# A change to a kernel

A Trainium2 kernel in raw Bass. Each change is traced through the code before it is run; then its result is given, and at the end why.

## The inputs

From the reference program:

~~~python
kernel_name = 'mk_decoder_preln_d4_seqx_r8_3357f6'
~~~

The reference program's inputs, by name, type and shape:

~~~text
x: float32 [8, 128, 128]
ctx_1024: float32 [8, 128, 128]
mask_BxSxS2_bf0: bool [8, 128, 128]
L0_attn_Wq: float32 [128, 1024]
L0_attn_Wkv: float32 [128, 64]
L0_attn_null_kv: float32 [64]
L0_attn_Wout: float32 [1024, 128]
L0_xattn_Wk: float32 [128, 128]
L0_xattn_bk: float32 [128]
L0_xattn_Wq: float32 [128, 128]
L0_xattn_bq: float32 [128]
L0_xattn_Wv: float32 [128, 128]
L0_xattn_bv: float32 [128]
L0_xattn_W1: float32 [128, 512]
L0_xattn_b1: float32 [512]
L0_xattn_W2: float32 [512, 128]
L0_xattn_b2: float32 [128]
L0_ffn_w_gate: float32 [512, 128]
L0_ffn_w_up: float32 [512, 128]
L0_ffn_w_down: float32 [128, 512]
L1_attn_in_proj_w: float32 [644, 128]
L1_attn_conv_w: float32 [384, 4]
L1_attn_conv_b: float32 [384]
L1_attn_init_states: float32 [4, 64, 64]
L1_attn_dt_bias: float32 [4]
L1_attn_A_log: float32 [4]
L1_attn_D: float32 [4]
L1_attn_norm_w: float32 [256]
L1_attn_out_proj_w: float32 [128, 256]
L1_xattn_wq_w: float32 [128, 128]
L1_xattn_wq_b: float32 [128]
L1_xattn_wk_w: float32 [128, 128]
L1_xattn_wk_b: float32 [128]
L1_xattn_wv_w: float32 [128, 128]
L1_xattn_wv_b: float32 [128]
L1_xattn_wo_w: float32 [128, 128]
L1_xattn_wo_b: float32 [128]
L1_ffn_router_scale: float32 [128]
L1_ffn_router_w: float32 [128, 8]
L1_ffn_gating_w: float32 [8, 2, 256, 128]
L1_ffn_linear_w: float32 [8, 256, 128]
L1_ffn_per_expert_scale: float32 [8]
L2_attn_Wq: float32 [128, 768]
L2_attn_Wk: float32 [128, 768]
L2_attn_Wv: float32 [128, 1536]
L2_attn_Wg: float32 [128, 1536]
L2_attn_Wo: float32 [1536, 128]
L2_attn_conv_q: float32 [768, 4]
L2_attn_conv_k: float32 [768, 4]
L2_attn_conv_v: float32 [1536, 4]
L2_attn_Wgk: float32 [128, 12]
L2_attn_Wb: float32 [128, 12]
L2_attn_b_b: float32 [12]
L2_attn_A_log: float32 [12]
L2_attn_dt_bias: float32 [12]
L2_attn_g_norm_weight: float32 [128]
L2_xattn_w_q: float32 [128, 128]
L2_xattn_b_q: float32 [128]
L2_xattn_w_k: float32 [128, 128]
L2_xattn_b_k: float32 [128]
L2_xattn_w_v: float32 [128, 128]
L2_xattn_b_v: float32 [128]
L2_xattn_w_o: float32 [128, 128]
L2_xattn_b_o: float32 [128]
L2_ffn_router_w: float32 [64, 128]
L2_ffn_correction_bias: float32 [64]
L2_ffn_up_w: float32 [64, 128, 64]
L2_ffn_down_w: float32 [64, 64, 128]
L2_ffn_shared_up_w: float32 [128, 256]
L2_ffn_shared_down_w: float32 [256, 128]
L3_attn_w_r: float32 [128, 128]
L3_attn_w_k: float32 [128, 128]
L3_attn_w_v: float32 [128, 128]
L3_attn_w_g: float32 [128, 128]
L3_attn_w_o: float32 [128, 128]
L3_attn_time_maa_k: float32 [128]
L3_attn_time_maa_v: float32 [128]
L3_attn_time_maa_r: float32 [128]
L3_attn_time_maa_g: float32 [128]
L3_attn_time_decay: float32 [16]
L3_attn_time_faaaa: float32 [16]
L3_attn_ln_g: float32 [128]
L3_attn_ln_b: float32 [128]
L3_xattn_Wq: float32 [128, 128]
L3_xattn_Wk: float32 [128, 128]
L3_xattn_Wv: float32 [128, 128]
L3_xattn_Wo: float32 [128, 128]
L3_ffn_W1: float32 [8, 128, 512]
L3_ffn_b1: float32 [8, 512]
L3_ffn_W2: float32 [8, 512, 128]
L3_ffn_b2: float32 [8, 128]
L3_ffn_Wr: float32 [128, 8]
L3_ffn_br: float32 [8]
~~~

## The kernel

This version passes the check below. Parts that the changes do not touch are left out, as marked.

~~~python
import numpy as np
import concourse.bass as bass
from concourse import mybir
F32 = mybir.dt.float32
BF16 = mybir.dt.bfloat16
U8 = mybir.dt.uint8
ALU = mybir.AluOpType
ACT = mybir.ActivationFunctionType
X = mybir.AxisListType.X
B, T, D = 8, 128, 128
H, HD = 16, 8
TOK = B * T
HALF = 512
# ... lines 14 to 34 left out
class Stage:
    def __init__(self, nc, name):
        self.nc, self.name = nc, name
        self.scope = nc.cleanup_on_exit()
    def __enter__(self):
        self.scope.__enter__()
        return self
    def __exit__(self, *exc):
        self.scope.__exit__(*exc)
    def sb(self, name, shape, dtype=F32):
        return self.nc.alloc_sbuf_tensor(f"{self.name}_{name}", shape, dtype)
    def sem(self, name):
        return self.nc.alloc_semaphore(f"{self.name}_{name}")
class Pack:
    def __init__(self, tile, places, loaded):
        self.tile, self.places, self.loaded = tile, places, loaded
# ... lines 51 to 62 left out
def layer_norm(nc, g, st, loads, awaited):
    norm = Norm(nc, g, st, name="first_")
    with nc.Block() as block:
        @block.sync
        def _(sp):
            start_loads(sp, loads, awaited)
        @block.vector
        def _(dve):
            for half in range(2):
                norm.take_moments(dve, half)
            for half in range(2):
                norm.scale(dve, half)
        @block.gpsimd
        def _(pool):
            for half in range(2):
                norm.invert(pool, half)
        @block.tensor
        def _(pe):
            for half in range(2):
                norm.turn(pe, half, g.bank[half])
        @block.scalar
        def _(act):
            for half in range(2):
                norm.keep(act, half, g.bank[half])
def start_loads(sp, loads, awaited):
    for pack, source in loads:
# ... lines 89 to 123 stand in the diff
                    nc.vector.tensor_copy(g.corner_bf[part, :], g.ident[part, part])
                nc.vector.tensor_copy(g.causal_bf[:, 0, :], g.const["neg_causal"])
                nc.vector.tensor_copy(g.shifted_bf[:, 0, :], g.const["neg_shifted"])
                nc.vector.tensor_reduce(g.in_group[:], g.const["head"].rearrange("p (i r) -> p r i", r=4), X, ALU.add)
            @block.gpsimd
            def _(pool):
                nc.gpsimd.memset(g.norm_scratch[4][:], -0.5)
class Norm:
    def __init__(self, nc, g, st, ahead=False, name="norm_"):
        self.nc, self.g = nc, g
        name = "ahead_" if ahead else name
        (self.var_ready, self.rstd_ready, self.h_ready, self.turned, self.hT_kept) = (
            st.sem(name + s) for s in ("var_ready", "rstd_ready", "h_ready", "turned", "hT_kept"))
# ... lines 137 to 145 left out
    def take_moments(self, dve, half, eps=1e-5):
# ... lines 147 to 172 left out
    def turn(self, pe, half, bank):
        if half < self.kept:
            return
        for j in range(4):
            if half >= self.scaled:
                pe.wait_ge(self.h_ready, 4 * (half - self.scaled) + j + 1)
            last = self.nc.tensor.transpose(bank[:, j * T:(j + 1) * T], self.g.h[:, 4 * half + j, :], self.g.ident)
        last.then_inc(self.turned, 1)
    def await_turned(self, engine, half):
        if half >= self.kept:
            engine.wait_ge(self.turned, half + 1 - self.kept)
    def keep(self, act, half, bank):
# ... lines 185 to 187 left out
        self.nc.scalar.activation(self.g.hT[:, half * HALF:(half + 1) * HALF], bank[:], ACT.Copy).then_inc(self.hT_kept, 1)
# ... lines 189 to 191 left out
def multi_query_attention(nc, g, w, st):
    NH, DH, Q = 16, 64, 4
    UNITS = B * NH // Q
    SCALE = DH ** -0.5
    W = T + 2
# ... lines 197 to 200 left out
    p, pT, oT = st.sb("p", [T, 4, Q, W]), st.sb("pT", [T, 3, Q * T]), st.sb("oT", [128, 4, 2 * T])
    (made, kept_act, kept_dve, null_ready, null_done, scored, shifted, exped, inverted, normed, turned, pT_kept_act,
     pT_kept_dve, mixed, oT_kept, projected, added) = (
        st.sem(s) for s in ("made", "kept_act", "kept_dve", "null_ready", "null_done", "scored", "shifted", "exped",
# ... lines 205 to 211 stand in the diff
    BY_ACT = (0, 2, 3, 5, 8, 10, 13, 15, 17, 19)
    BY_DVE = (1, 4, 6, 7, 9, 11, 12, 14, 16, 18, 20, 21)
# ... lines 214 to 219 stand in the diff
        else:
            engine.wait_ge(kept_dve, BY_DVE.index(i) + 1)
    def await_pT(engine, m):
        engine.wait_ge(pT_kept_dve if m % 2 else pT_kept_act, m // 2 + 1)
    def queries(i):
        j, half = (Q0.index(i), 0) if i in Q0 else (Q1.index(i), 1)
        return qT[:, j, half * HALF:(half + 1) * HALF]
# ... lines 227 to 231 left out
    with nc.Block() as block:
        @block.sync
        def _(sp):
            start_loads(sp, st.loads, [])
        @block.gpsimd
        def _(pool):
            nc.gpsimd.memset(causal[:, T:W], 0.0)
            nc.gpsimd.tensor_copy(causal[:, 0:T], g.causal_bf[:, 0, :]).then_inc(null_ready, 1)
            pool.wait_ge(w.loaded, 16)
            nc.gpsimd.tensor_tensor(kvT[:, :, T], bc(w["null2"][:, 0], 1, B), bc(w["null2"][:, 1], 1, B), ALU.add)
            nc.gpsimd.tensor_tensor(kvT[:, :, T + 1], bc(w["null2"][:, 0], 1, B), bc(w["null2"][:, 1], 1, B), ALU.add)
            nc.gpsimd.tensor_tensor(null_wide[:], bc(w["null2"][:, 0], 1, T), bc(w["null2"][:, 1], 1, T),
                                    ALU.add).then_inc(null_ready, 1)
            norm.invert(pool, 0)
            norm.invert(pool, 1)
            for m in range(UNITS):
                pool.wait_ge(inverted, m + 1)
                nc.gpsimd.tensor_tensor(p[:, m % 4, :, 0:T], p[:, m % 4, :, 0:T], bc(inv[:, m % 4, :], 2, T),
                                        ALU.mult).then_inc(normed, 1)
                if m == 25:
                    ahead.invert(pool, 0)
        @block.tensor
        def _(pe):
            def make(i, lhsT, half):
                if i >= 4:
                    await_kept(pe, i - 4)
                nc.tensor.matmul(part(i)[:], lhsT, g.hT[:, half * HALF:(half + 1) * HALF], start=True, stop=True).then_inc(made, 1)
# ... lines 259 to 268 left out
            def scores(s):
# ... lines 270 to 280 left out
                if s >= 3:
                    pe.wait_ge(exped, s - 2)
# ... lines 283 to 292 left out
            def turn(m):
# ... lines 294 to 296 left out
                for i in range(Q):
                    last = nc.tensor.transpose(tps[:, i * T:(i + 1) * T], p[:, m % 4, i, 0:T], g.ident)
                last.then_inc(turned, 1)
            def mix(m):
                await_pT(pe, m)
# ... lines 302 to 320 stand in the diff
            pe.wait_ge(w.loaded, 16)
            pe.wait_ge(null_ready, 2)
            for j in range(NH // 2):
# ... lines 324 to 339 left out
            scores(1)
            make_queries(Q0[7])
            make(KV1, w["wkv2"], 1)
# ... lines 343 to 350 stand in the diff
                if 0 <= s - 4 < UNITS:
                    mix(s - 4)
                if s - 2 < UNITS:
                    turn(s - 2)
# ... lines 355 to 360 stand in the diff
                act.wait_ge(norm.turned, half + 1)
                nc.scalar.activation(g.hT[:, half * HALF:(half + 1) * HALF], part(3 * half)[:], ACT.Copy).then_inc(kept_act, 1)
            def keep_queries(i):
                act.wait_ge(made, MADE.index(i) + 1)
                nc.scalar.activation(queries(i), part(i)[:], ACT.Copy).then_inc(kept_act, 1)
            def weigh(s):
                act.wait_ge(shifted, s + 1)
                if s >= 4:
                    act.wait_ge(turned, s - 3)
# ... lines 370 to 376 left out
                last.then_inc(exped, 1)
            def keep_turned(m):
                act.wait_ge(turned, m + 1)
                if m >= 3:
                    act.wait_ge(mixed, m - 2)
                nc.scalar.activation(pT[:, m % 3, :], tps[:], ACT.Copy).then_inc(pT_kept_act, 1)
# ... lines 383 to 394 left out
            for s in range(2, UNITS + 2):
                if s < UNITS:
                    weigh(s)
                if s % 2 == 0:
# ... lines 399 to 404 stand in the diff
                dve.wait_ge(made, MADE.index(i) + 1)
                nc.vector.tensor_copy(keys(half), rows_of(part(i)[:], 4)).then_inc(kept_dve, 1)
            def keep_queries(i):
# ... lines 408 to 418 left out
            def invert(m):
                dve.wait_ge(exped, m + 1)
                nc.vector.reciprocal(inv[:, m % 4, :], sums[:, m % 4, :]).then_inc(inverted, 1)
            def keep_turned(m):
                dve.wait_ge(turned, m + 1)
                if m >= 3:
                    dve.wait_ge(mixed, m - 2)
                nc.vector.tensor_copy(pT[:, m % 3, :], tps[:]).then_inc(pT_kept_dve, 1)
            def keep_mixed(m):
                dve.wait_ge(mixed, m + 1)
                if m >= 4:
                    dve.wait_ge(projected, (m - 4) // 2 + 1)
# ... lines 431 to 437 stand in the diff
            norm.scale(dve, 1)
            keep_keys(KV0, 0)
            dve.wait_ge(null_done, 1)
# ... lines 441 to 457 left out
            for s in range(2, UNITS + 6):
                if s % 2 == 1 and 0 <= s - 7:
                    add((s - 7) // 2)
                if s % 2 == 0 and 0 <= s - 3 < UNITS:
                    keep_turned(s - 3)
                if s < UNITS:
                    find_shift(s)
                if 2 <= s - 1 < UNITS:
                    invert(s - 1)
                if 0 <= s - 4 < UNITS:
# ... lines 468 to 471 left out
                if s == 29:
                    dve.wait_ge(norm.turned, 2)
                    ahead.scale(dve, 0)
    g.norm_scaled, g.norm_kept = 1, 1
def small_head_attention(nc, g, w, st, scale, keys_from, shared_mask=None, per_sequence=False, out_weight=None):
# ... lines 477 to 479 left out
    FIRST = HALF // 2 if split else HALF
# ... lines 481 to 484 left out
    shift, kT, minus = st.sb("shift", [128, 4]), st.sb("kT", [128, HALF]), st.sb("minus", [128, 4, T])
    slots = values[:].rearrange("p b (j s) (t d) -> p (b j) (s t) d", s=2, d=HD)[:, :, 0::5, :]
    counters = values[:].rearrange("p b (j s) d -> p (b j) (s d)", s=2)[:, :, 2 * HD::4 * HD + 1]
    qT, oT = st.sb("qT", [128, TOK]), st.sb("oT", [128, TOK])
# ... lines 489 to 491 left out
    (cleared, shift_ready, minus_ready, places_ready, mask_ready, copies_ready, mask_made, mask_kept, q_made, q_kept, k_made, k_made_too, k_kept, k_kept_by_dve, k_kept_too,
     kT_kept, v_made, v_kept, biased, scored, topped, top_turned, topT_kept, flipped, exped, mixed, raw_kept, turned,
     normed, o_turned, oT_kept, projected, added) = (
        st.sem(s) for s in ("cleared", "shift_ready", "minus_ready", "places_ready", "mask_ready", "copies_ready", "mask_made", "mask_kept", "q_made",
# ... lines 496 to 498 left out
    bank = g.bank
# ... lines 500 to 509 left out
    turned_bank, out_bank = bank[4], bank[5][:, 0:D]
# ... lines 511 to 515 left out
    with nc.Block() as block:
        @block.sync
        def _(sp):
            start_loads(sp, st.loads, [])
        @block.gpsimd
        def _(pool):
# ... lines 522 to 529 left out
            pool.wait_ge(w.loaded, 16)
# ... lines 531 to 562 left out
        def _(pe):
# ... lines 564 to 595 left out
            def scores(n):
# ... lines 597 to 608 left out
                if n >= 4:
                    pe.wait_ge(oT_kept, n - 3)
# ... lines 611 to 631 left out
            def flip_scores(n):
# ... lines 633 to 638 left out
                if n >= 1:
                    pe.wait_ge(exped, G * n)
                if n >= 2:
                    pe.wait_ge(normed, n - 1)
                if n >= 4 and out_weight is not None:
                    pe.wait_ge(added, n - 3)
# ... lines 645 to 664 left out
            def mix_values(n):
                pe.wait_ge(exped, G * (n + 1))
# ... lines 667 to 675 left out
            def turn_out(n):
# ... lines 677 to 679 left out
                if n >= 1:
                    pe.wait_ge(oT_kept, n)
                nc.tensor.transpose(o_bank, o[:].rearrange("p m s d -> p (m s d)"), g.ident).then_inc(o_turned, 1)
            def turn_top(n):
                pe.wait_ge(topped, G * (n + 1))
                nc.tensor.transpose(top_bank, top[:], g.ident).then_inc(top_turned, 1)
            def project(n):
                pe.wait_ge(oT_kept, n + 1)
                if n + 3 < B:
                    pe.wait_ge(exped, G * (n + 3) + 2)
                if n >= 1:
                    pe.wait_ge(added, n)
                nc.tensor.matmul(out_bank, oT[:, n * T:(n + 1) * T], out_weight, start=True, stop=True).then_inc(projected, 1)
            def turn_mixed(n):
                pe.wait_ge(raw_kept, n + 1)
                if n + 1 < B:
                    pe.wait_ge(exped, G * (n + 1) + 1)
# ... lines 697 to 700 left out
                last.then_inc(turned, 1)
            pe.wait_ge(w.loaded, 16)
# ... lines 703 to 873 left out
def attention_with_mlp(nc, g, w, st):
    NJ = 4
    bank = g.bank
    oT, hid = small_head_attention(nc, g, w, st, 1.0, g.hT, shared_mask=g.shifted_bf[:, 0, :])
# ... lines 878 to 882 left out
        def _(pool):
            ahead.invert(pool, 0)
        @block.tensor
        def _(pe):
            for m in range(2 * NJ):
                j, half = m % NJ, m // NJ
                if m >= 6:
                    pe.wait_ge(kept, m - 5)
                if m == 5:
                    ternary.average(pe, bank[7])
                nc.tensor.matmul(bank[m % 6][:], w["w1"][:, j * 128:(j + 1) * 128],
                                 oT[:, half * HALF:(half + 1) * HALF], start=True, stop=True).then_inc(up, 1)
            for b in range(B):
                if b % 4 == 0:
                    pe.wait_ge(kept, NJ * (b // 4 + 1))
                if b == 4:
                    pe.wait_ge(ternary.unit_ready, 1)
                for j in range(NJ):
                    last = nc.tensor.matmul(bank[6 + b // 4][:, (b % 4) * D:(b % 4 + 1) * D],
                                            hid[:, j, b * T:(b + 1) * T], w["w2"][:, j * D:(j + 1) * D],
                                            start=(j == 0), stop=(j == NJ - 1))
                if b % 4 == 3:
                    last.then_inc(down, 1)
        @block.scalar
        def _(act):
            for m in range(2 * NJ):
                j, half = m % NJ, m // NJ
                act.wait_ge(up, m + 1)
                nc.scalar.activation(hid[:, j, half * HALF:(half + 1) * HALF], bank[m % 6][:], ACT.Gelu,
                                     bias=w["b1"][:, j:j + 1]).then_inc(kept, 1)
        @block.vector
        def _(dve):
            def add(half):
                b = slice(4 * half, 4 * half + 4)
                dve.wait_ge(down, half + 1)
                nc.vector.tensor_tensor(g.x[:, b, :], g.x[:, b, :], rows_of(bank[6 + half][:], 4), ALU.add)
            ternary.sum_rows(dve)
            nc.vector.tensor_tensor(g.x[:], g.x[:], bc(w["b2"], 1, B), ALU.add)
            ternary.round_weights(dve, bank[7])
            dve.drain()
            add(0)
            dve.drain()
            ahead.take_moments(dve, 0)
            add(1)
# ... lines 927 to 956 left out
class SoftmaxRouter:
    E = 8
    def __init__(self, nc, g, w, st):
        self.nc, self.g, self.w = nc, g, w
        E = self.E
# ... lines 962 to 964 left out
        self.made, self.centered, self.exped, self.routed, self.combine_turned, self.combT_kept, self.biases = (
            st.sem(s) for s in ("made", "centered", "exped", "routed", "combine_turned", "combT_kept", "biases"))
# ... lines 967 to 993 left out
        for half in range(2):
# ... lines 995 to 1020 left out
        for half in range(2):
            b = slice(4 * half, 4 * half + 4)
            self.nc.vector.tensor_tensor(self.g.x[:, b, :], self.g.x[:, b, :], rows_of(self.g.bank[6 + half][:], 4), ALU.add)
class RenormedRouter:
    E = 8
    def __init__(self, nc, g, w, st):
        self.nc, self.g, self.w = nc, g, w
        E = self.E
# ... lines 1029 to 1033 left out
        self.power_set, self.squared, self.rms_ready, self.router_ready, self.made, self.centered, self.exped = (
            st.sem(s) for s in ("power_set", "squared", "rms_ready", "router_ready", "made", "centered", "exped"))
# ... lines 1036 to 1090 left out
class GroupedRouter:
    E, G, SCALE = 64, 8, 2.5
    def __init__(self, nc, g, w, st):
        self.nc, self.g, self.w = nc, g, w
        E, G = self.E, self.G
# ... lines 1096 to 1180 left out
def many_experts(nc, g, w, st):
    SHARED, TILES, AHEAD, BATCH, RING = 2, 32, 20, 4, 3
    PER_HALF = SHARED + TILES
    UNITS = 2 * PER_HALF
    norm, route = Norm(nc, g, st), GroupedRouter(nc, g, w, st)
    bank = g.bank
# ... lines 1187 to 1190 left out
    shares = nc.dram_tensor("L2_ffn_shares", (route.E, 2, HALF), F32).ap()
    (hidden, relued, squared, weighed, summed, y_kept, y_turned, share_turned, share_kept, share_written) = (
        st.sem(s) for s in ("hidden", "relued", "squared", "weighed", "summed", "y_kept", "y_turned", "share_turned",
                            "share_kept", "share_written"))
# ... lines 1195 to 1197 left out
        half, j = k // PER_HALF, k % PER_HALF
        return half, j < SHARED, (TILES + j if j < SHARED else j - SHARED)
    def weighed_before(k):
        half, j = k // PER_HALF, k % PER_HALF
        return TILES * half + max(j - SHARED, 0)
    with nc.Block() as block:
        @block.sync
        def _(sp):
# ... lines 1206 to 1208 left out
            def load_shares(m):
# ... lines 1210 to 1212 left out
                source = shares[2 * BATCH * q:2 * BATCH * (q + 1), half, :].rearrange("(j e) t -> e j t", e=2)
# ... lines 1214 to 1226 left out
        def _(pool):
            norm.invert(pool, 0)
            norm.invert(pool, 1)
        @block.tensor
        def _(pe):
# ... lines 1232 to 1257 left out
            pe.wait_ge(w.loaded, 16)
# ... lines 1259 to 1281 left out
        def _(act):
# ... lines 1283 to 1290 left out
            def keep_shares(half):
                act.wait_ge(share_turned, half + 1)
                nc.scalar.activation(shareT[:, half, :], bank[6 + half][0:route.E, :], ACT.Copy).then_inc(share_kept, 1)
            def keep_outputs(half):
                act.wait_ge(summed, PER_HALF * (half + 1))
                act.wait_ge(share_written, 32)
                nc.scalar.activation(yT[:, half, :], out[half][:], ACT.Copy).then_inc(y_kept, 1)
# ... lines 1298 to 1313 left out
        def _(dve):
# ... lines 1315 to 1326 left out
            dve.wait_ge(w.loaded, 16)
# ... lines 1328 to 1349 left out
def gated_experts(nc, g, w, st):
    E, TILES = 8, 2
    norm, route = Norm(nc, g, st), RenormedRouter(nc, g, w, st)
    bank = g.bank
    act_out, aT = st.sb("act_out", [128, 2, TILES, HALF]), st.sb("aT", [128, 2, TILES, HALF])
    hidden, activated, gated, summed, added = (st.sem(s) for s in ("hidden", "activated", "gated", "summed", "added"))
    up, out = bank[0:4], bank[4:6]
    UNITS = 2 * E
    def unit(m):
        return m // E, m % E, m % 2
    with nc.Block() as block:
        @block.sync
        def _(sp):
            start_loads(sp, st.loads, [])
        @block.gpsimd
        def _(pool):
            norm.invert(pool, 0)
            norm.invert(pool, 1)
            route.gpsimd(pool)
        @block.tensor
        def _(pe):
# ... lines 1371 to 1379 left out
            def project_down(m):
                half, ex, u = unit(m)
                pe.wait_ge(gated, TILES * (m + 1))
                if m >= 2:
                    pe.wait_ge(added, m - 1)
# ... lines 1385 to 1390 left out
            pe.wait_ge(w.loaded, 16)
# ... lines 1392 to 1402 left out
        def _(act):
            norm.keep(act, 0, bank[6])
            for m in range(UNITS):
                half, ex, u = unit(m)
                if m == 1:
                    norm.keep(act, 1, out[0])
                if m == 2:
                    route.scalar(act)
                for j in range(TILES):
                    act.wait_ge(hidden, 2 * TILES * m + j + 1)
                    if m >= 2:
                        act.wait_ge(gated, TILES * (m - 2) + j + 1)
                    nc.scalar.activation(act_out[:, u, j, :], up[j][:], ACT.Gelu_apprx_tanh).then_inc(activated, 1)
        @block.vector
        def _(dve):
# ... lines 1418 to 1426 left out
            def weigh(m):
# ... lines 1428 to 1435 left out
                last.then_inc(added, 1)
# ... lines 1437 to 1447 left out
def wide_experts(nc, g, w, st):
    E, TILES = 8, 4
    norm, route = Norm(nc, g, st), SoftmaxRouter(nc, g, w, st)
    bank = g.bank
    rows, shift = g.bias_rows, st.sb("shift", [128, E * TILES])
    aT = st.sb("aT", [128, 2, TILES, HALF])
    rows_turned, shift_kept, hidden, activated, summed, added = (
        st.sem(s) for s in ("rows_turned", "shift_kept", "hidden", "activated", "summed", "added"))
    up, out = bank[0:4], bank[4:6]
    UNITS, LATE = 2 * E, 3
    def unit(m):
        return m // E, m % E, m % 2
    with nc.Block() as block:
        @block.gpsimd
        def _(pool):
            norm.invert(pool, 0)
            norm.invert(pool, 1)
        @block.tensor
        def _(pe):
# ... lines 1467 to 1474 left out
            def project_down(m):
                half, ex, u = unit(m)
                pe.wait_ge(activated, TILES * (m + 1))
                if m >= 2:
                    pe.wait_ge(added, m - 1)
# ... lines 1480 to 1485 left out
            pe.wait_ge(w.loaded, 16)
            pe.wait_ge(g.bias_loaded, 16)
            nc.tensor.transpose(bank[6][:, 0:E * TILES], rows, g.ident[0:E * TILES, 0:E * TILES]).then_inc(rows_turned, 1)
# ... lines 1489 to 1503 left out
        def _(act):
            act.wait_ge(rows_turned, 1)
            nc.scalar.activation(shift[:], bank[6][:, 0:E * TILES], ACT.Copy).then_inc(shift_kept, 1)
            act.wait_ge(shift_kept, 1)
            norm.keep(act, 0, out[0])
            norm.keep(act, 1, out[1])
            for m in range(UNITS):
                half, ex, u = unit(m)
                if m == 1:
                    route.scalar(act)
                if m >= 2:
                    act.wait_ge(summed, m - 1)
                for j in range(TILES):
                    act.wait_ge(hidden, TILES * m + j + 1)
                    nc.scalar.activation(aT[:, u, j, :], up[j][:], ACT.Gelu,
                                         bias=shift[:, TILES * ex + j:TILES * ex + j + 1]).then_inc(activated, 1)
                if m == LATE + 1:
                    route.keep_weights(act)
        @block.vector
        def _(dve):
            def weigh(m):
                half, ex, u = unit(m)
                dve.wait_ge(summed, m + 1)
                dve.drain()
                for b in range(4):
                    seq = 4 * half + b
                    last = nc.vector.scalar_tensor_tensor(g.x[:, seq, :], out[u][:, b * D:(b + 1) * D],
                                                          route.combine[:, seq, ex:ex + 1], g.x[:, seq, :],
                                                          ALU.mult, ALU.add)
                last.then_inc(added, 1)
            norm.take_moments(dve, 0)
            norm.take_moments(dve, 1)
            norm.scale(dve, 0)
            norm.scale(dve, 1)
            route.vector(dve)
            for m in range(UNITS):
                weigh(m)
                if m == LATE:
                    dve.drain()
                    route.add_biases(dve)
def ternary_ffn(nc, g, w, st):
    INNER, PAIRS = HALF, B // 2
    bank, wq, unit = g.bank, g.ternary_wq, g.ternary_unit
# ... lines 1547 to 1551 left out
    prodf, prodq = st.sb("prodf", [T, 2, INNER]), st.sb("prodq", [T, 2, INNER], BF16)
    peak2, inv2, out_scale = (st.sb(s, [T, B]) for s in ("peak2", "inv2", "out_scale"))
    prodT, table = st.sb("prodT", [128, 2, 4, T], BF16), st.sb("table", [T, 1])
    quantised, h_turned, hqT_kept, hidden, silu_ready, prod_ready, inverted, scaled, rounded, prod_turned, prodT_kept, made, added = (
        st.sem(s) for s in ("quantised", "h_turned", "hqT_kept", "hidden", "silu_ready", "prod_ready", "inverted", "scaled",
                            "rounded", "prod_turned", "prodT_kept", "made", "added"))
    gate, up, tps, out = bank[0:2], bank[2:4], g.bank_bf[4:6], bank[6:8]
    with nc.Block() as block:
        @block.sync
        def _(sp):
            start_loads(sp, st.loads, [])
        @block.gpsimd
        def _(pool):
            norm.invert(pool, 0)
            norm.invert(pool, 1)
            ahead.invert(pool, 0)
        @block.tensor
        def _(pe):
            def turn_rows(half):
                pe.wait_ge(quantised, half + 1)
                for j in range(4):
                    last = nc.tensor.transpose(tps[half][:, j * T:(j + 1) * T], hq[:, 4 * half + j, :], g.ident_bf[:])
# ... lines 1574 to 1585 left out
            def turn_products(q):
# ... lines 1587 to 1589 left out
                for u in range(2):
                    if q >= 1:
                        pe.wait_ge(prodT_kept, 2 * q + u - 1)
                    for j in range(4):
                        last = nc.tensor.transpose(tps[u][:, j * T:(j + 1) * T], prodq[:, u, j * 128:(j + 1) * 128], g.ident_bf[:])
                    last.then_inc(prod_turned, 1)
            def project(q):
                for u in range(2):
                    pe.wait_ge(prodT_kept, 2 * q + u + 1)
                    if q >= 1:
                        pe.wait_ge(added, 2 * q + u - 1)
                    for j in range(4):
                        last = nc.tensor.matmul(out[u][:, 0:D], prodT[:, u, j, :], wq[:, 2, j * D:(j + 1) * D],
                                                start=(j == 0), stop=(j == 3))
                    last.then_inc(made, 1)
            turn_rows(0)
            make_hidden(0)
            turn_rows(1)
            make_hidden(1)
            for q in range(PAIRS):
                turn_products(q)
                if q + 2 < PAIRS:
                    make_hidden(q + 2)
                project(q)
        @block.scalar
        def _(act):
            def keep_rows(half):
                act.wait_ge(h_turned, half + 1)
                nc.scalar.activation(hqT[:, half * HALF:(half + 1) * HALF], tps[half][:, 0:HALF], ACT.Copy).then_inc(hqT_kept, 1)
# ... lines 1619 to 1625 left out
            def scale(q):
# ... lines 1627 to 1629 left out
                for u in range(2):
                    n = 2 * q + u
                    last = nc.scalar.activation(prodf[:, u, :], prod[:, q % 2, u, :], ACT.Copy, scale=inv2[:, n:n + 1])
                last.then_inc(scaled, 1)
            def keep_products(q):
                for u in range(2):
                    act.wait_ge(prod_turned, 2 * q + u + 1)
                    if q >= 1:
                        act.wait_ge(made, 2 * q + u - 1)
                    nc.scalar.activation(prodT[:, u, :, :], rows_of(tps[u][:, 0:HALF], 4), ACT.Copy).then_inc(prodT_kept, 1)
            nc.scalar.activation(table[:], g.ident[:, 0:1], ACT.Silu)
            keep_rows(0)
            silu(0)
            keep_rows(1)
            for q in range(PAIRS):
                scale(q)
                if q + 1 < PAIRS:
# ... lines 1647 to 1649 left out
        def _(dve):
# ... lines 1651 to 1687 left out
            def add(q):
                for n in (2 * q, 2 * q + 1):
                    dve.wait_ge(made, n + 1)
                    nc.vector.scalar_tensor_tensor(g.x[:, n, :], out[n % 2][:, 0:D], out_scale[:, n:n + 1], g.x[:, n, :],
                                                   ALU.mult, ALU.add).then_inc(added, 1)
# ... lines 1693 to 1714 left out
def time_mix(nc, g, w, st):
    bank = g.bank
# ... lines 1717 to 1735 left out
    (cleared, padded, weights_blended, rate_ready, decays, root_ready, consts_turned, consts_kept, group_sums, centering_ready,
     r_made, r_kept, k_made, k_kept, v_made, v_kept, g_made, g_kept, scored, decayed, mixed, y_kept, c_made, c_kept, var_made,
     var_ready, rstd_ready, rstd_turned, rstdT_kept, spread, scaled, gated, made, added) = (st.sem(x) for x in names)
# ... lines 1739 to 1747 left out
    with nc.Block() as block:
        @block.sync
        def _(sp):
            start_loads(sp, st.loads, [])
            for i in range(4):
                sp.dma_start(g.mask8[32 * i:32 * i + 32], g.dram["mask"].rearrange("b (c p) k -> p b c k", p=32)).then_inc(
                    g.mask_loaded, 16)
            bias_at = g.packs["L3_ffn"].places["b1"][0]
            sp.dma_start(g.bias_rows, g.dram["L3_ffn"][0:1, bias_at:bias_at + g.bias_rows.shape[0] * 128].rearrange(
                "o (a b) -> (o a) b", b=128)).then_inc(g.bias_loaded, 16)
        @block.gpsimd
        def _(pool):
# ... lines 1760 to 1766 left out
            pool.wait_ge(w.loaded, 16)
# ... lines 1768 to 1787 left out
        def _(pe):
            def turn_consts():
                nc.tensor.transpose(const_bank[:, 0:T], w["ln_g"], g.ident)
                nc.tensor.transpose(const_bank[:, T:2 * T], w["ln_b"], g.ident)
                nc.tensor.transpose(const_bank[0:H, 2 * T:3 * T], g.const["head"], g.ident).then_inc(consts_turned, 1)
# ... lines 1793 to 1854 left out
            def project(q):
                pe.wait_ge(gated, q + 1)
                for i in range(2):
                    last = nc.tensor.matmul(last_bank[q][:, PAIR + i * D:PAIR + (i + 1) * D], z[:, q % 2, i * T:(i + 1) * T], w["w_o"],
                                            start=True, stop=True)
                last.then_inc(made, 1)
            pe.wait_ge(w.loaded, 16)
# ... lines 1862 to 1913 left out
        def _(act):
# ... lines 1915 to 1917 left out
            def keep_hT(half):
                act.wait_ge(norm.turned, half + 1)
                nc.scalar.activation(hTp[:, 4 * half:4 * half + 4, 1:T + 1], rows_of(turn_bank[half][:], 4),
                                     ACT.Copy).then_inc(norm.hT_kept, 1)
# ... lines 1922 to 1926 left out
            def keep_k(half):
                act.wait_ge(k_made, half + 1)
                nc.scalar.activation(kT[:, cols(half)], k_bank[half][:], ACT.Copy).then_inc(k_kept, 1)
            def keep_values(half):
                act.wait_ge(cleared, half + 1)
                act.wait_ge(v_made, half + 1)
                nc.scalar.activation(slots[:, 4 * half:4 * half + 4].rearrange("p b j s d -> p (b j) s d"),
                                     v_bank[half][:].rearrange("p (m s d) -> p m s d", s=4, d=HD), ACT.Copy).then_inc(v_kept, 1)
# ... lines 1935 to 1937 left out
            def keep_y(q):
# ... lines 1939 to 1941 left out
                nc.scalar.activation(yT[:, q % 2, :], y_bank[:, 0:PAIR], ACT.Copy).then_inc(y_kept, 1)
# ... lines 1943 to 1949 left out
            def keep_rstdT(q):
# ... lines 1951 to 1953 left out
                nc.scalar.activation(rstdT[:, q % 2, :], small_bank[0:H, PAIR:2 * PAIR], ACT.Copy).then_inc(rstdT_kept, 1)
# ... lines 1955 to 1957 left out
            act.wait_ge(w.loaded, 16)
            nc.scalar.activation(rate[:, 0, :], w["decay"], ACT.Exp).then_inc(rate_ready, 1)
            act.wait_ge(rate_ready, 1)
            nc.scalar.activation(rate[:, 1, :], rate[:, 0, :], ACT.Copy, scale=-1.0).then_inc(rate_ready, 1)
            act.wait_ge(consts_turned, 1)
            nc.scalar.activation(ln_cols[:], const_bank[:, 0:2 * T:T], ACT.Copy)
            nc.scalar.activation(headT[:], const_bank[0:H, 2 * T:3 * T], ACT.Copy).then_inc(consts_kept, 1)
            act.wait_ge(rate_ready, 2)
            act.wait_ge(g.tables.loaded, 16)
# ... lines 1967 to 2089 left out
def state_space(nc, g, w, st):
    norm = Norm(nc, g, st)
    NH, DH, DS, TAPS = 4, 64, 64, 4
    DI = NH * DH
    bank = g.bank
# ... lines 2095 to 2101 left out
        st.sem(x) for x in ("proj", "raw_kept", "convolved", "z_made", "z_kept", "dt_made", "pads_set", "abs_ready",
                            "e_ready", "u_ready", "log_ready", "rate_ready"))
    with nc.Block() as block:
        @block.sync
        def _(sp):
            start_loads(sp, st.loads, st.awaited)
        @block.gpsimd
        def _(pool):
            norm.invert(pool, 0)
            norm.invert(pool, 1)
            nc.gpsimd.memset(raw[:, :, :, 0:TAPS - 1], 0.0).then_inc(pads_set, 1)
# ... lines 2113 to 2202 left out
    staged, exponents, prods, decay_ready, pairs, summed, y_made, rms_ready, y_ready, y_turned, yT_kept, made, added = (
        st.sem(x) for x in ("staged", "exponents", "prods", "decay_ready", "pairs", "summed", "y_made", "rms_ready", "y_ready",
                            "y_turned", "yT_kept", "made", "added"))
# ... lines 2206 to 2213 left out
        def _(pool):
            def step(i, r):
                if has_unit(i, r, 0, PER):
                    n, u = sequence(i, r)
                    pool.wait_ge(prods, done(n - 2))
                    nc.gpsimd.tensor_copy(xs[:, u, :, :], c[:, 0:2, n, :])
                    nc.gpsimd.tensor_copy(bcs[:, u, :, :], c[0:DS, 2:4, n, :])
                    nc.gpsimd.tensor_tensor(later[:, u, :, :], bc(g.tables["gt"], 1, NH), bc(a[:, n, :], 2, T),
                                            ALU.mult).then_inc(staged, 1)
                if has_unit(i, r, 2, PER):
                    n, u = sequence(i, r - 2)
                    pool.wait_ge(y_made, done(n))
                    nc.gpsimd.tensor_tensor(rstd[:, u:u + 1], meansq[:, u:u + 1], power[:], ALU.pow).then_inc(rms_ready, 1)
            nc.gpsimd.memset(power[:], -0.5)
            credit(pool, staged, rms_ready)
            pipeline(pool, step, PER, LAG)
# ... lines 2230 to 2272 left out
        def _(act):
            def step(i, r):
                if has_unit(i, r, 0, PER):
                    n, u = sequence(i, r)
                    act.wait_ge(exponents, done(n))
                    act.wait_ge(summed, done(n - 2))
                    nc.scalar.activation(decay[:, u, :, :], rows_of(seg[u][:], NH), ACT.Exp)
                    nc.scalar.activation(decay0[:, u, :], mixed[u][:, T + DI:T + DI + NH], ACT.Exp).then_inc(decay_ready, 1)
                if has_unit(i, r, 2, PER):
                    n, u = sequence(i, r - 2)
                    act.wait_ge(y_turned, done(n))
                    act.wait_ge(made, done(n - 2))
                    nc.scalar.activation(yT[:, u, :, :], rows_of(yps[:, 0:DI], 2), ACT.Copy).then_inc(yT_kept, 1)
            credit(act, decay_ready, yT_kept)
            pipeline(act, step, PER, LAG)
# ... lines 2288 to 2329 left out
def delta_rule(nc, g, w, st):
    norm, ahead = Norm(nc, g, st), Norm(nc, g, st, ahead=True)
    NH, DK, DV, TAPS, G, NB = 12, 64, 128, 4, 4, 32
# ... lines 2333 to 2335 left out
    bank, banks = g.bank, g.banks
# ... lines 2337 to 2382 left out
     var_ready, rstd_ready, gated, o_turned, yT_kept, out_made, added) = (st.sem(x) for x in names)
# ... lines 2384 to 2430 left out
    with nc.Block() as block:
        @block.sync
        def _(sp):
            start_loads(sp, st.loads, [])
# ... lines 2435 to 2487 left out
                last = nc.gpsimd.tensor_copy(pick[:, i, 2 * i:2 * i + 2], g.const["half"])
# ... lines 2489 to 2516 left out
        def _(pe):
            def project(M):
                hg, m = M // 8, M % 8
                if M == 0:
                    norm.await_kept(pe, 0)
                if hg == 0:
                    if m >= 3:
                        tile_read(pe, M - 3)
                elif m < 2:
                    pe.wait_ge(p_ready, B * hg)
                else:
                    tile_read(pe, M - 2)
                for half in range(2):
                    if M == 0 and half == 1:
                        norm.await_kept(pe, 1)
                    last = nc.tensor.matmul(bank[pair_at(M) + half], weights_of(M)[0], g.hT[:, half * HALF:(half + 1) * HALF],
                                            start=True, stop=True)
                last.then_inc(proj, 1)
# ... lines 2535 to 2764 left out
        def _(act):
# ... lines 2766 to 2861 left out
            act.wait_ge(w.loaded, 16)
# ... lines 2863 to 2936 left out
        def _(dve):
# ... lines 2938 to 3068 left out
            def add_outputs(k):
                n = k % B
                dve.wait_ge(out_made, k + 1)
                nc.vector.tensor_tensor(g.x[:, n, :], g.x[:, n, :], out_of(k)[:, 0:D], ALU.add).then_inc(added, 1)
# ... lines 3073 to 3092 left out
            dve.wait_ge(w.loaded, 16)
# ... lines 3094 to 3176 left out
def build(nc, dram, out, layouts, first=0, last=12):
    g = Net()
    g.dram = dram
    g.banks = nc.alloc_psum_tensor("banks", [128, 8, HALF], F32)
    g.bank = [g.banks[:, n, :] for n in range(8)]
    g.bank_bf = [t[:].bitcast(BF16) for t in g.bank]
    sb = nc.alloc_sbuf_tensor
    g.x, g.h = sb("x", [T, B, D], F32), sb("h", [T, B, D], F32)
    g.hT, g.ctxT = sb("hT", [D, TOK], F32), sb("ctxT", [D, TOK], F32)
# ... lines 3186 to 3191 stand in the diff
    x_loaded, stored = nc.alloc_semaphore("x_loaded"), nc.alloc_semaphore("stored")
    g.x_loaded = x_loaded
    g.norm_rooted, g.norm_scaled, g.norm_kept = 0, 0, 0
    g.ternary_wq, g.ternary_unit = sb("ternary_wq", [128, 3, HALF], BF16), sb("ternary_unit", [128, 3], F32)
    g.region_a = sb("region_a", [128, max(layouts[n][1] for n in ("L1_ffn", "L2_ffn"))], F32)
# ... lines 3197 to 3202 stand in the diff
    first_c, last_c = ("L1_attn", "L1_xattn"), ("L3_attn", "L3_xattn")
    g.region_c = sb("region_c", [128, sum(layouts[n][1] for n in first_c)], F32)
    def place(name):
        places, cols = layouts[name]
        if name in ("L1_ffn", "L2_ffn"):
            tile = g.region_a[:, 0:cols]
# ... lines 3209 to 3221 left out
        return Pack(tile, places, nc.alloc_semaphore(f"{name}_loaded"))
    g.const, g.tables = place("const"), place("tables")
    run = STAGES[first:last]
    packs = g.packs = {name: place(name) for name, _ in run}
    late = {"L1_attn": ["L2_attn"], "L2_xattn": ["L2_ffn", "L3_attn", "L3_xattn", "L3_ffn"]}
    late = {at: [n for n in names if n in packs] if at in packs else [] for at, names in late.items()}
    g.ident = g.const["ident"]
# ... lines 3229 to 3235 stand in the diff
            st.loads = [(packs[n], dram[n]) for n in late.get(name, [])]
            awaited = [g.tables] if name == tables_from else []
            st.awaited = awaited
            if stage not in NORM_INSIDE or (awaited and stage is delta_rule):
                layer_norm(nc, g, st, st.loads, awaited)
                if stage is delta_rule:
                    g.norm_scaled, g.norm_kept = 2, 2
            stage(nc, g, packs[name], st)
    with nc.Block() as block:
        @block.sync
        def _(sp):
            sp.dma_start(out.rearrange("b t d -> t b d"), g.x[:]).then_inc(stored, 16)
            sp.wait_ge(stored, 16)
def constants():
    r, c = np.arange(128)[:, None], np.arange(128)[None, :]
    f = np.float32
    return [
        ("ident", np.eye(128, dtype=f)),
# ... lines 3254 to 3361 left out
def program(nc, arrays, layouts, first=0, last=12):
    dram = {k: nc.dram_tensor(f"in_{k}", a.shape, mybir.dt.from_np(a.dtype), kind="ExternalInput").ap()
# ... lines 3364 to 3374 left out
~~~

## The check

Each version is built for the chip and then run in the instruction-level simulator with its race detector on. The run must end, and the outputs must be finite and agree with the reference within bounds. A version can fail by a data race, a semaphore race, a deadlock, NaN or inf, wrong values, a read of memory that it has not written, or a refusal by the build. The simulator fills memory that was never written with NaN and refuses most reads of bytes that still belong to an earlier tile.

## Change 1, to the kernel above

~~~diff
--- before.py
+++ after.py
@@ -89,35 +89,19 @@
         sp.dma_start(pack.tile, source).then_inc(pack.loaded, 16)
     for pack in awaited:
         sp.wait_ge(pack.loaded, 16)
-def turn_context(nc, g, loads):
-    with Stage(nc, "context") as st:
-        ctx = st.sb("ctx", [T, B, D])
-        loaded, turned = st.sem("loaded"), st.sem("turned")
-        with nc.Block() as block:
+def begin(nc, g, loads):
+    with nc.Block() as block:
             @block.sync
             def _(sp):
                 sp.dma_start(g.const.tile, g.dram["const"]).then_inc(g.const.loaded, 16)
                 sp.dma_start(g.x[:], g.dram["x"].rearrange("b t d -> t b d")).then_inc(g.x_loaded, 16)
-                sp.dma_start(ctx[:], g.dram["ctx_1024"].rearrange("b t d -> t b d")).then_inc(loaded, 16)
-                for pack, source in loads:
+                for i, (pack, source) in enumerate(loads):
                     sp.dma_start(pack.tile, source).then_inc(pack.loaded, 16)
-            @block.tensor
-            def _(pe):
-                pe.wait_ge(g.const.loaded, 16)
-                pe.wait_ge(loaded, 16)
-                for half in range(2):
-                    for j in range(4):
-                        last = nc.tensor.transpose(g.bank[half][:, j * T:(j + 1) * T], ctx[:, 4 * half + j, :], g.ident)
-                    last.then_inc(turned, 1)
-            @block.scalar
-            def _(act):
-                for half in range(2):
-                    act.wait_ge(turned, half + 1)
-                    nc.scalar.activation(g.ctxT[:, half * HALF:(half + 1) * HALF], g.bank[half][:], ACT.Copy)
+                    if i == 2:
+                        sp.dma_start(g.ctx, g.dram["ctx_1024"].rearrange("b t d -> t b d")).then_inc(g.ctx_loaded, 16)
             @block.vector
             def _(dve):
                 dve.wait_ge(g.const.loaded, 16)
-                dve.wait_ge(g.x_loaded, 16)
                 nc.vector.tensor_copy(g.ident_bf[:], g.ident)
                 for i in range(4):
                     part = slice(32 * i, 32 * i + 32)
@@ -205,7 +189,9 @@
                             "inverted", "normed", "turned", "pT_kept_act", "pT_kept_dve", "mixed", "oT_kept",
                             "projected", "added"))
     bank = g.bank
-    tps, oT_bank, out_bank = bank[6], bank[7][:, 0:2 * T], bank[7][:, 2 * T:3 * T]
+    ctx_turned = st.sem("ctx_turned")
+    tps, oT_bank = bank[6], bank[7][:, 0:2 * T]
+    LAST_OUT = {13: 5, 14: 2, 15: 3}
     KV0, VAL0, KV1, VAL1 = 1, 7, 12, 21
     Q0 = (2, 4, 5, 6, 8, 9, 10, 11)
     Q1 = tuple(range(13, 21))
@@ -214,6 +200,8 @@
     MADE = tuple(i for i in range(22) if i not in (0, 3))
     def part(i):
         return bank[4 + i % 4]
+    def out_bank(h):
+        return bank[LAST_OUT[h]][:, 0:D] if h in LAST_OUT else bank[7][:, 2 * T:3 * T]
     def await_kept(engine, i):
         if i in BY_ACT:
             engine.wait_ge(kept_act, BY_ACT.index(i) + 1)
@@ -302,19 +290,23 @@
                 if m >= 1:
                     pe.wait_ge(oT_kept, m)
                 if m >= 3:
-                    pe.wait_ge(added, (m - 1) // 2)
+                    pe.wait_ge(added, min((m - 1) // 2, 13))
                 for a in range(2):
                     last = nc.tensor.matmul(oT_bank[64 * a:64 * a + 64, :], kv[:, m // 4, :],
                                             pT[:, m % 3, 2 * a * T:2 * (a + 1) * T], start=True, stop=True)
                 last.then_inc(mixed, 1)
             def project(h):
-                pe.wait_ge(oT_kept, min(2 * h + 3, UNITS))
-                if h >= 1:
-                    pe.wait_ge(added, h)
+                if h in LAST_OUT:
+                    pe.wait_ge(oT_kept, 2 * h + 2)
+                    pe.wait_ge(exped, (30, 32, 32)[h - 13])
+                else:
+                    pe.wait_ge(oT_kept, 2 * h + 3)
+                    if h >= 1:
+                        pe.wait_ge(added, h)
                 for m in (2 * h, 2 * h + 1):
                     for j in range(2):
                         pair = 2 * (m % 4) + j
-                        last = nc.tensor.matmul(out_bank, oT[:, m % 4, j * T:(j + 1) * T],
+                        last = nc.tensor.matmul(out_bank(h), oT[:, m % 4, j * T:(j + 1) * T],
                                                 w["wout"][:, pair * D:(pair + 1) * D],
                                                 start=(m % 2 == 0 and j == 0), stop=(m % 2 == 1 and j == 1))
                 last.then_inc(projected, 1)
@@ -343,8 +335,15 @@
             for i in Q1:
                 make_queries(i)
             make_values(VAL1, 1)
+            def turn_context(half):
+                if half == 0:
+                    pe.wait_ge(g.ctx_loaded, 16)
+                    pe.wait_ge(exped, 31)
+                for j in range(4):
+                    last = nc.tensor.transpose(bank[half][:, j * T:(j + 1) * T], g.ctx[:, 4 * half + j, :], g.ident)
+                last.then_inc(ctx_turned, 1)
             for s in range(2, UNITS + 6):
-                if s % 2 == 1 and 0 <= s - 7:
+                if s % 2 == 1 and 0 <= s - 7 < UNITS - 4:
                     project((s - 7) // 2)
                 if s < UNITS:
                     scores(s)
@@ -355,6 +354,14 @@
                 if s == 32:
                     pe.wait_ge(exped, 30)
                     ahead.turn(pe, 0, bank[4])
+                if s == 33:
+                    turn_context(0)
+                if s == 34:
+                    turn_context(1)
+                if s == 35:
+                    project(14)
+                if s == 37:
+                    project(15)
         @block.scalar
         def _(act):
             def keep_hT(half):
@@ -399,6 +406,9 @@
                     keep_turned(s - 2)
                 if s == 32:
                     ahead.keep(act, 0, bank[4])
+            for half in range(2):
+                act.wait_ge(ctx_turned, half + 1)
+                nc.scalar.activation(g.ctxT[:, half * HALF:(half + 1) * HALF], bank[half][:], ACT.Copy)
         @block.vector
         def _(dve):
             def keep_keys(i, half):
@@ -431,7 +441,8 @@
                 nc.vector.tensor_copy(oT[:, m % 4, :], oT_bank).then_inc(oT_kept, 1)
             def add(h):
                 dve.wait_ge(projected, h + 1)
-                nc.vector.tensor_tensor(g.x[:, h // 2, :], g.x[:, h // 2, :], out_bank, ALU.add).then_inc(added, 1)
+                nc.vector.tensor_tensor(g.x[:, h // 2, :], g.x[:, h // 2, :], out_bank(h), ALU.add).then_inc(added, 1)
+            dve.wait_ge(g.x_loaded, 16)
             norm.take_moments(dve, 0)
             norm.take_moments(dve, 1)
             norm.scale(dve, 0)
@@ -3186,6 +3197,7 @@
     g.ident_bf = sb("ident_bf", [T, T], BF16)
     g.causal_bf, g.shifted_bf = sb("causal_bf", [T, 1, T], BF16), sb("shifted_bf", [T, 1, T], BF16)
     g.in_group, g.corner_bf = sb("in_group", [128, 4], F32), sb("corner_bf", [128, 32], BF16)
+    g.ctx_loaded = nc.alloc_semaphore("ctx_loaded")
     g.mask_loaded, g.bias_loaded = nc.alloc_semaphore("mask_loaded"), nc.alloc_semaphore("bias_loaded")
     g.norm_scratch = [sb("norm_stats", [T, B, 6], F32), sb("norm_moments", [T, B, 2], F32)] + [
         sb(f"norm_{n}", [T, B], F32) for n in ("var", "rstd", "power")]
@@ -3197,6 +3209,7 @@
     first_b = ("L0_attn", "L0_xattn", "L0_ffn")
     g.mask8 = g.region_a[:, 6144:7168].bitcast(U8).rearrange("p (b c k) -> p b c k", b=B, c=4)
     g.bias_rows = g.region_a[0:32, 7168:7296]
+    g.ctx = g.region_a[:, 7168:8192].rearrange("p (b d) -> p b d", b=B)
     g.mask_parts = g.region_a[:, 0:2048].bitcast(BF16).rearrange("p (b c k) -> p b c k", b=B, c=4)
     g.region_b = sb("region_b", [128, max(sum(layouts[n][1] for n in first_b), layouts["L2_attn"][1],
                                           layouts["L3_ffn"][1])], F32)
@@ -3229,7 +3242,7 @@
     early = [name for name, _ in run if not any(name in names for names in late.values())]
     early.insert(3, "tables")
     packs["tables"] = g.tables
-    turn_context(nc, g, [(packs[n], dram[n]) for n in early])
+    begin(nc, g, [(packs[n], dram[n]) for n in early])
     tables_from = next((name for name, _ in run if name in [n for n, _ in STAGES[3:]]), None)
     for name, stage in run:
         with Stage(nc, name) as st:
~~~

### Trace

1. Hunks in order.
- `turn_context` becomes `begin`: the stage tile `ctx`, its PE transposes through banks 0 and 1 and its ACT copies go. A DMA into `g.ctx` is issued after the third pack. The vector wait on `g.x_loaded` goes.
- Attention setup: new semaphore `ctx_turned`, `LAST_OUT = {13: 5, 14: 2, 15: 3}`, function `out_bank(h)`.
- `mix`: the wait on `added` is capped at 13.
- `project`: new waits for h = 13, 14, 15, and a new output bank.
- PE: `turn_context(half)` into banks 0 and 1; project(14) and project(15) move to the ends of trips 35 and 37.
- ACT: two copies to `g.ctxT` after its loop.
- DVE: `add` uses `out_bank(h)`; a wait on `g.x_loaded` precedes the moments.
- `build`: `g.ctx_loaded`, `g.ctx` as columns 7168:8192 of `region_a`, call to `begin`.

2. Removed waits: who still orders `g.x`? In `begin` the DVE work reads only `g.ident` and `g.const`, behind `dve.wait_ge(g.const.loaded, 16)`. The first printed use of x in the attention is `norm.take_moments(dve, 0)`, directly behind `dve.wait_ge(g.x_loaded, 16)`. Pool's invert, PE's turn and ACT's keep use statistics, h or banks. The other printed x accesses of the stage, the adds, are on DVE too. The PE wait on `g.const.loaded` also left, but DVE waits for it before the first block ends, and PE reads `g.ident` only in the next block. This ordering closes.

3. Is `g.ctx` in bounds and undisturbed? Region_a is as wide as the larger of L1_ffn and L2_ffn. `many_experts` names its DRAM tensor "L2_ffn_shares" and has 34 tiles of 128 columns in each of two projections, about 8704 columns, so 8192 should be inside. L1_ffn is an early load into `g.region_a[:, 0:cols]`, in flight beside ctx. The stage table is left out. `gated_experts` is the natural L1_ffn: 8 experts × (4 + 2) tiles × 128 = 6144 columns plus small router data, below 7168. The exact layout is not printed, so this stays a residual risk. L2_ffn arrives at L2_xattn, and `mask8` and `bias_rows` in `time_mix`; both should be blocks later.

4. Who writes `g.ctx` before its read? The DMA increments `g.ctx_loaded` by 16 once; PE waits for 16 before the first transpose. The full run has more than three early packs, so `i == 2` is reached. `g.ctx` is made before `begin` is called. Dim 0 of the destination is the 128 partitions, and each partition gets 8 × 128 fp32, matching the source rearranged to t b d.

5. Which units own banks 0 to 5? Lines 270 to 292 are partly left out. A unit has 4 × 130 = 520 columns, so it needs two banks; `if s >= 3: pe.wait_ge(exped, s - 2)` is a ring of three. The passing `pe.wait_ge(exped, 30)` before bank 4 places unit 29 in banks 4 and 5 (29 % 3 = 2). Unit 30 is then in 0 and 1, unit 31 in 2 and 3.
- project(13), bank 5: exped >= 30 covers unit 29.
- turn_context, banks 0 and 1: exped >= 31 covers unit 30.
- project(14) and (15), banks 2 and 3: exped >= 32 covers unit 31.
The DVE maximum precedes exp through `shifted`, so both readers are finished. Bank 4, with `ahead.keep`, is separate from all of these.

6. Bank 7 with the looser waits. Adds of h <= 12 read it. project(12) is issued at s=31, then mix(27) waits added >= min(13, 13) = 13, meaning add(12) finished. mix(28) to mix(31) also wait 13, and later adds read banks 5, 2 and 3. Each mix also waits oT_kept >= m, so the copy of m-1 has left the bank. The old `2 * h + 3` kept project out of bank 7 during the copy; the new outputs are elsewhere and need only 2h+2. For h=13 that is 28, units 26 and 27; for h=15 it is 32.

7. oT slots: keep_mixed(30) overwrites slot 2, holding unit 26, and waits projected >= 14, which is project(13). keep_mixed(31) waits 14 also, for slot 3 and unit 27. Units 28 and 29 in slots 0 and 1 have no later overwriter.

8. Deadlock, last trips.
- PE s=33: project(13) needs oT_kept 28, from DVE trip 31. mix(29) needs oT_kept 29, from DVE trip 32, then turn(31), then turn_context(0) needs exped 31, from ACT trip 30.
- DVE s=33: add(13) needs projected 14, at the head of PE trip 33; then keep_mixed(29).
- s=34: mix(30), turn_context(1); DVE keep_turned(31), then keep_mixed(30).
- s=35: PE mix(31) needs oT_kept 31 and pT_kept_dve 16, both from DVE trip 34. Then project(14) needs oT_kept 30 and exped 32. DVE add(14) waits projected 15, which mix(31) does not depend on; keep_mixed(31) follows.
- s=37: project(15) needs oT_kept 32, from DVE trip 35; add(15) then takes projected 16.
`range(2, UNITS + 6)` ends at 37, so each project happens once: the early condition stops at s-7 = 26, h = 13. No cycle.

9. Does dropping `added` from the late projects break DVE's read-after-write on x? The Trainium skill's Vector engine page warns that the DRAIN alone does not protect it. add(12) and add(13) both touch x[:, 6]: PE waited added >= 13 in mix(27) before project(13), which add(13) waits for. add(14) and add(15) both touch x[:, 7]. Here project(15) waits oT_kept 32, raised by keep_mixed(31), a DVE instruction issued after add(14). The PSUM page describes VectorE's queue as strict FIFO with increments on completion, and the Vector page says one intervening DVE op removes the stale read. Both signs agree, so the chain to add(15) holds.

10. ACT's tail: after trip 33 it waits ctx_turned 1, then 2, each raised once by PE's last transpose of a half. It reads bank 0 while PE may write bank 1, different banks. Banks 0 and 1 have no later writer in the block. `g.ctxT` is read in no printed part of this stage; later stages come after the block. The copy is PSUM fp32 to SBUF fp32 and the transposes are 128 by 128 fp32, legal on their engines.

11. Accumulation: each late project starts with its first of four matmuls and has its bank alone, so its `start` clears no other live group. Added persistent space is zero because ctx aliases region_a; two semaphores are small growth.

12. Weighing: no failure followed from the printed lines. The riskiest new accesses are project(14) and (15) into banks 2 and 3, closed by `pe.wait_ge(exped, (30, 32, 32)[h - 13])`, and add(15) after add(14), closed by the oT_kept 32 wait. The unseen part is L1_ffn's width against column 7168; an overlap would appear as a race between two DMAs. The forecast is a pass.

Verdict before the run: it passes the check (chance of passing: 85 in 100).

### Result

The version passed the check. It also gave the right result on a Trainium2 chip.

## Why change 1 passed

A near version read memory that it had not written, or went out of bounds:

~~~text
RuntimeError: Attempt to read data for sbuf tensor ctxT (id: 9) accessed memory that's uninitialized
~~~

From that version to this one (the hunks that bear on the fault; 4 others are left out):

~~~diff
--- before.py
+++ after.py
@@ -190,5 +190,7 @@
                             "projected", "added"))
     bank = g.bank
-    tps, oT_bank, out_bank = bank[6], bank[7][:, 0:2 * T], bank[7][:, 2 * T:3 * T]
+    ctx_turned = st.sem("ctx_turned")
+    tps, oT_bank = bank[6], bank[7][:, 0:2 * T]
+    LAST_OUT = {13: 5, 14: 2, 15: 3}
     KV0, VAL0, KV1, VAL1 = 1, 7, 12, 21
     Q0 = (2, 4, 5, 6, 8, 9, 10, 11)
@@ -328,6 +336,13 @@
                 make_queries(i)
             make_values(VAL1, 1)
+            def turn_context(half):
+                if half == 0:
+                    pe.wait_ge(g.ctx_loaded, 16)
+                    pe.wait_ge(exped, 31)
+                for j in range(4):
+                    last = nc.tensor.transpose(bank[half][:, j * T:(j + 1) * T], g.ctx[:, 4 * half + j, :], g.ident)
+                last.then_inc(ctx_turned, 1)
             for s in range(2, UNITS + 6):
-                if s % 2 == 1 and 0 <= s - 7:
+                if s % 2 == 1 and 0 <= s - 7 < UNITS - 4:
                     project((s - 7) // 2)
                 if s < UNITS:
@@ -340,4 +355,12 @@
                     pe.wait_ge(exped, 30)
                     ahead.turn(pe, 0, bank[4])
+                if s == 33:
+                    turn_context(0)
+                if s == 34:
+                    turn_context(1)
+                if s == 35:
+                    project(14)
+                if s == 37:
+                    project(15)
         @block.scalar
         def _(act):
@@ -384,4 +407,7 @@
                 if s == 32:
                     ahead.keep(act, 0, bank[4])
+            for half in range(2):
+                act.wait_ge(ctx_turned, half + 1)
+                nc.scalar.activation(g.ctxT[:, half * HALF:(half + 1) * HALF], bank[half][:], ACT.Copy)
         @block.vector
         def _(dve):
@@ -1541,5 +1567,4 @@
         st.sem(s) for s in ("quantised", "h_turned", "hqT_kept", "hidden", "silu_ready", "prod_ready", "inverted", "scaled",
                             "rounded", "prod_turned", "prodT_kept", "made", "added"))
-    ctx_turned = st.sem("ctx_turned")
     gate, up, tps, out = bank[0:2], bank[2:4], g.bank_bf[4:6], bank[6:8]
     with nc.Block() as block:
@@ -1589,9 +1614,4 @@
                                                 start=(j == 0), stop=(j == 3))
                     last.then_inc(made, 1)
-            pe.wait_ge(g.ctx_loaded, 16)
-            for half in range(2):
-                for j in range(4):
-                    last = nc.tensor.transpose(out[half][:, j * T:(j + 1) * T], g.ctx[:, 4 * half + j, :], g.ident)
-                last.then_inc(ctx_turned, 1)
             turn_rows(0)
             make_hidden(0)
@@ -1630,7 +1650,4 @@
                     nc.scalar.activation(prodT[:, u, :, :], rows_of(tps[u][:, 0:HALF], 4), ACT.Copy).then_inc(prodT_kept, 1)
             nc.scalar.activation(table[:], g.ident[:, 0:1], ACT.Silu)
-            for half in range(2):
-                act.wait_ge(ctx_turned, half + 1)
-                nc.scalar.activation(g.ctxT[:, half * HALF:(half + 1) * HALF], out[half][:], ACT.Copy)
             keep_rows(0)
             silu(0)
~~~

`g.ctxT` must be written before the first stage that reads it. The old `turn_context` ran before every stage. Its replacement `begin` loads `g.ctx` but does not write `g.ctxT`, so the writer had to move to an early enough stage.

Here it sits in `multi_query_attention`. PE waits `pe.wait_ge(g.ctx_loaded, 16)` and `pe.wait_ge(exped, 31)`, then transposes into banks 0 and 1. ACT waits `act.wait_ge(ctx_turned, half + 1)` and copies both halves to `g.ctxT`. All of that is in the block that ends this stage, before any later stage's block.

The near version had the same transposes and copies in `ternary_ffn`. Its message names `ctxT` as uninitialized, so some read ran ahead of those copies. The message does not name the reader. It may be `L0_xattn`, which `first_b` lists between `L0_attn` and `L0_ffn`, but the stage table and the reader are left out, so the printed lines do not settle it. The diff moves the writer from `ternary_ffn` to the attention stage, and that is what removes the early read.

The rule, write before first read, comes from the message and the stated check. The simulator run passed and the chip run gave the right result.

The trace in hindsight. The deciding step is 10: it places both `g.ctxT` copies in the attention block and says later stages come after it. It does not name the first reader, and step 12 ranks other accesses as riskier, so the main risk is closed only briefly. 

Step 3 guesses the width of L1_ffn and L2_ffn from stage bodies, and step 5 infers the bank ring and the order of the maximum from partly left-out lines. The pass shows no overlap or conflict that the check caught; it does not print the widths.

To carry over. When the producer of a shared buffer is moved out of a start-up block into a stage, find the first stage that reads the buffer and check that the new producer's block ends before it.
